# A change to a kernel

A Trainium2 kernel in raw Bass. Each change is traced through the code before it is run; then its result is given, and at the end why.

## The inputs

From the reference program:

~~~python
kernel_name = 'mk_gnn_preln_d1_gnn_r8_18fdc4'
~~~

The reference program's inputs, by name, type and shape:

~~~text
x: float32 [12500, 128]
src: int32 [400000]
dst: int32 [400000]
edge_attr_64: float32 [400000, 64]
L0_gnn_msg_w1: float32 [192, 128]
L0_gnn_msg_b1: float32 [128]
L0_gnn_msg_w2: float32 [128, 128]
L0_gnn_msg_b2: float32 [128]
L0_gnn_upd_w1: float32 [256, 128]
L0_gnn_upd_b1: float32 [128]
L0_gnn_upd_w2: float32 [128, 128]
L0_gnn_upd_b2: float32 [128]
~~~

## The kernel

This version passes the check below. Parts that the changes do not touch are left out, as marked.

~~~python
import itertools
import math
from contextlib import ExitStack
import concourse.bass as bass
from concourse import mybir
F32 = mybir.dt.float32
I32 = mybir.dt.int32
ALU = mybir.AluOpType
ACT = mybir.ActivationFunctionType
AX_X = mybir.AxisListType.X
P = 128
EDGES = 128
UNROLL = 5
PAIR = 8
PAIRS = 3
TILES_B = PAIRS * PAIR
SLOTS = 8
AHEAD = 5
SINGLE = (5, 6, 7, 1, 2, 3)
SINGLE_LATE = (5, 7, 2)
BATCH = 16
PARTS = 128 // BATCH
ROW_BYTES = 4 * 128
LEAD = 3
WINDOW = 80
WIDE = 256
EARLY = 3
ROWS = 4
BASES = 4
EPS = 1e-5
BACK = [1, 2, 2, 2, 2]
CREDIT = 6
def after(step, back=0):
    return step + (CREDIT + 1 - back)
def gnn_layer(nc, x, src, src_last, src_rows, dst_rows, dst_cols, attr, attr_last, w_src, w_attr, b_msg1, w_msg2_t, b_msg2, w_node, w_agg, b_upd1,
              w_upd2, b_upd2, out):
    N, D = x.shape
    BLOCKS = src.shape[0]
    K_ATTR = w_attr.shape[0]
    TILES_LAST = src_last.shape[1]
    ALL_TILES = BLOCKS * TILES_B + TILES_LAST
    LAST = BLOCKS
    PAIRS_LAST = -(-TILES_LAST // PAIR)
    CHUNKS = BLOCKS * PAIRS + PAIRS_LAST
    COLUMNS = PAIR // 2 * EDGES
    NP = N // (ROWS * UNROLL * 5)
    J = N // NP
    GROUPS = J // ROWS
    GBODIES = GROUPS // UNROLL
    BLOCK = UNROLL * ROWS
    GROUP = NP * ROWS
    WINDOWS = -(-N // WIDE)
    PADDED = max(WINDOWS * WIDE, N - 1 + WINDOW)
    ROUNDS = BLOCKS // SLOTS - 2
    FINAL = ROUNDS * SLOTS
    DP = dst_rows.shape[0]
    DT = dst_rows.shape[1] // EDGES
    CUT = [(0, NP // 16 * 16), (NP // 16 * 16, NP)]
    assert D == P and EARLY < SLOTS // 2 and TILES_LAST <= TILES_B and DP * DT >= ALL_TILES
    assert GROUPS % UNROLL == 0 and GBODIES > 4 and NP <= P and NP * J == N and UNROLL <= DT
    table = nc.dram_tensor("table", (N, D), F32, kind="Internal").ap()
    firsts = nc.dram_tensor("firsts", (1, DP * DT), F32, kind="Internal").ap()
    x_rows = x.rearrange("(g p r) d -> p g r d", p=NP, r=ROWS)
    out_rows = out.rearrange("(g p r) d -> p g r d", p=NP, r=ROWS)
    table_rows = table.rearrange("(g p r) d -> p g r d", p=NP, r=ROWS)
    FINISH = {}
    for g in range(GROUPS - 1):
        share = ((GROUP * (g + 1) + 60) / N) ** 0.5
        b = max(FINAL + g // 2, math.ceil(share * ALL_TILES / TILES_B) + 1)
        if b < BLOCKS:
            FINISH[g] = b
    REST = range(len(FINISH), GROUPS)
    assert FINAL in FINISH.values() and len(REST) <= 2
    with ExitStack() as ctx:
        def sb(name, shape, dt=F32):
            return ctx.enter_context(nc.sbuf_tensor(name, shape, dt))
        def ps(name, shape):
            return ctx.enter_context(nc.psum_tensor(name, shape, F32))
        def sem(name):
            return ctx.enter_context(nc.semaphore(name))
# ... lines 81 to 97 left out
        update = sb("update", [P, PADDED])
# ... lines 99 to 105 left out
        index = sb("index", [P, SLOTS, TILES_B], I32)
        rows = sb("rows", [P, SLOTS // 2, TILES_B, D])
        rows_late = x_all[:, 0:SLOTS // 2 * TILES_B * D].rearrange("p (s t d) -> p s t d", s=SLOTS // 2, t=TILES_B)
        attrs = sb("attrs", [2 * K_ATTR, 2, PAIRS * COLUMNS])
        NODE = UNROLL * ROWS
# ... lines 111 to 113 left out
        first_bc = space[:, 0:ALL_TILES]
        base_bc = space[:, ALL_TILES:ALL_TILES + CHUNKS]
        spot = ALL_TILES + CHUNKS
        stats = space[0:NP, spot:spot + BLOCK * 6].rearrange("p (b q) -> p b q", q=6)
        mean_sum, mean_gap, squares = (space[0:NP, spot + BLOCK * q:spot + BLOCK * (q + 1)] for q in (6, 7, 8))
        rstd = space[0:NP, spot + BLOCK * 9:spot + BLOCK * 9 + J]
        shift = space[0:NP, spot + BLOCK * 9 + J:spot + BLOCK * 9 + 2 * J]
        firsts_sb = sb("firsts_sb", [DP, DT])
        h_space = sb("h_space", [P, UNROLL * ROWS * D])
        iota_sb = space[:, 0:WIDE]
# ... lines 124 to 131 left out
        part = h_space[:, spot:spot + 2 * PAIRS * WINDOW].rearrange("p (s w) -> p s w", s=2)
        part_wide = h_space[:, spot:spot + WIDE]
        spot += 2 * PAIRS * WINDOW
        mask_sum = h_space[0:EDGES, spot:spot + 2 * PAIRS * WINDOW].rearrange("p (s w) -> p s w", s=2)
        assert PAIR * P <= 2 * ROWS * D and WIDE <= 2 * PAIRS * WINDOW
        h_t = attrs[:, :, :].rearrange("p s e -> p (s e)")[:, 0:UNROLL * ROWS * NP].rearrange("p (k e) -> p k e", k=UNROLL)
        table_out = rows[0:NP, SLOTS // 2 - 1].rearrange("p t d -> p (t d)")[:, 0:UNROLL * ROWS * D]\
            .rearrange("p (k r d) -> p k r d", k=UNROLL, r=ROWS)
        stats_early = sb("stats_early", [P, PAIR, 6])
        sum_early = sb("sum_early", [P, PAIR])
        gap_early = sb("gap_early", [P, PAIR])
        squares_early = sb("squares_early", [P, PAIR])
        rstd_early = sb("rstd_early", [P, EARLY * PAIRS, PAIR])
        shift_early = sb("shift_early", [P, EARLY * PAIRS, PAIR])
        rel = sb("rel", [P, PAIR])
        offsets = sb("offsets", list(src_rows.shape), I32)
        pre = ps("pre", [P, 2, 1024])
        seg = ps("seg", [P, 2, 512])
        spare = ps("spare", [P, 512])
        iota_ps = ps("iota_ps", [P, 512])
# ... lines 152 to 209 left out
        index_next_loaded = sem("index_next_loaded")
# ... lines 211 to 213 left out
        index_early_loaded = sem("index_early_loaded")
# ... lines 215 to 227 left out
        W_LOADS = [(w_src_sb[:, :], w_src), (w_node_sb[:, :], w_node), (b_msg1_bc[:, :], b_msg1.to_broadcast([P, D])),
                   (b_upd1_col[:, :], b_upd1)]
        W_LATE = [(w_msg2_t_sb[:, :], w_msg2_t), (b_msg2_col[:, :], b_msg2), (w_agg_sb[:, :], w_agg),
                  (w_attr_sb[0:K_ATTR, 0:D], w_attr), (w_attr_sb[K_ATTR:, D:], w_attr), (w_upd2_sb[:, :], w_upd2),
                  (b_upd2_bc[:, :], b_upd2.to_broadcast([P, D]))]
        def last_one(b):
            return isinstance(b, int) and b == LAST
        def tiles_of(b, q):
            return min(PAIR, TILES_LAST - q * PAIR) if last_one(b) else PAIR
        def pairs_of(b):
            return PAIRS_LAST if last_one(b) else PAIRS
        def pair_slot(j, q):
            return (j + q) % 2
        def columns(j, q, tiles):
            return pre[0:EDGES, pair_slot(j, q), 0:tiles * D]
        def slot_rows(j):
            return rows[0:EDGES, j] if j < SLOTS // 2 else rows_late[0:EDGES, j - SLOTS // 2]
        def block_of(i, j):
            return i * SLOTS + j
        def ahead(i, j, blocks=1):
            return (i, j + blocks) if j + blocks < SLOTS else (i + 1, j + blocks - SLOTS)
        def single(i, j):
            b = block_of(i, j)
            late = isinstance(i, int) and i - (j < SINGLE[0]) >= ROUNDS
            return j in (SINGLE_LATE if late else SINGLE) and (not isinstance(i, int) or i >= 1) and (not isinstance(b, int) or b < LAST)
        def singles(i, j):
            return sum(single(n, j) for n in range(1, i + 1)) if isinstance(i, int) else i
        def landings(i, j, q):
            full = 16 * PAIR
            if q < PAIRS - 1 or j not in SINGLE or (isinstance(i, int) and i == 0):
                return i * full + 16 * tiles_of(block_of(i, j), q)
            if isinstance(i, int):
                return i * full + 16 * tiles_of(block_of(i, j), q) - 16 * singles(i, j)
            return full + i * (full - 16)
        def gathers(i, j, q):
            return tiles_of(block_of(i, j), q) - (1 if q == PAIRS - 1 and single(i, j) else 0)
        table_bytes = table.bitcast(mybir.dt.uint8).rearrange("(a n) d -> a (n d)", a=1)
        fetches = itertools.count()
        def fetch_rows(engine, half, i, j, part, parts):
            late = isinstance(i, int) and i >= ROUNDS
            if late and half == 1:
                return
            each = PARTS if late else PARTS // 2
            tiles = SINGLE_LATE if late else SINGLE
            total = len(tiles) * each
            step = j * parts + part
            for m in range(step * total // (SLOTS * parts), (step + 1) * total // (SLOTS * parts)):
                n, k = divmod(m, each)
                s = tiles[n]
                round_of = i + 1 if s < SINGLE[0] else i
                if not single(round_of, s):
                    continue
                if k == 0:
                    engine.wait_ge(hidden_summed, (block_of(round_of, s) - SLOTS) * PAIRS + PAIRS)
                site = next(fetches)
                registers = [engine.alloc_register(f"row{e}_of_fetch{site}") for e in range(BATCH)]
                line = SINGLE.index(s) * PARTS + half * each + k
                engine.load(registers, offsets[line:line + 1, bass.ds((round_of - 1) * BATCH, BATCH)])
                for e in range(BATCH):
                    p = (half * each + k) * BATCH + e
                    offset = bass.RuntimeValue.of_register_unchecked(registers[e], min_val=0, max_val=(N - 1) * ROW_BYTES)
                    engine.dma_start(slot_rows(s)[p:p + 1, TILES_B - 1, :].bitcast(mybir.dt.uint8), table_bytes[:, bass.ds(offset, ROW_BYTES)])\
                        .then_inc(rows_landed[s], 16)
        def behind(i, j, blocks):
            return (i, j - blocks) if j >= blocks else (i - 1, j - blocks + SLOTS)
        def exists(i, j, q=0):
            b = block_of(i, j)
            return not isinstance(b, int) or 0 <= b < LAST or (b == LAST and q < PAIRS_LAST)
        def rounds_of(i):
            return range(min(SLOTS, LAST + 1 - i * SLOTS))
        def need(engine, semaphore, count):
            if not isinstance(count, int) or count > 0:
                engine.wait_ge(semaphore, count)
        block = ctx.enter_context(nc.Block())
        @block.sync
        def _(sp):
            sp.dma_start(index[0:EDGES, 0:EARLY, :], src[0:EARLY].rearrange("b p t -> p b t")).then_inc(index_early_loaded, 16)
            for k in range(UNROLL):
                sp.dma_start(x_nodes[0:CUT[0][1], k], x_rows[0:CUT[0][1], k]).then_inc(x_loaded[k], 16)
            sp.wait_ge(w_loaded, 16 * len(W_LOADS))
            for b, loaded in enumerate(x_block_loaded, 1):
                g, end = b * UNROLL, GROUPS if b == 3 else (b + 1) * UNROLL
                for p, q in CUT:
                    sp.dma_start(x_nodes[p:q, g:end], x_rows[p:q, g:end]).then_inc(loaded, 16)
            for tile, source in W_LATE:
                sp.dma_start(tile, source).then_inc(w_late_loaded, 16)
            sp.dma_start(offsets[:, :], src_rows).then_inc(row_index_loaded, 16)
            def load_index(i, j):
                b = block_of(i, j)
                if isinstance(b, int) and b == LAST:
                    sp.dma_start(index[0:EDGES, j, 0:TILES_LAST], src_last).then_inc(index_loaded[j], 16)
                else:
                    sp.dma_start(index[0:EDGES, j, :], src[bass.ds(b, 1)].rearrange("a p t -> p (a t)")).then_inc(index_loaded[j], 16)
            def store_table(i):
                for k in range(UNROLL):
                    g = i * UNROLL + k
                    sp.wait_ge(table_made, after(g))
                    for p, q in CUT:
                        sp.dma_start(table_rows[p:q, bass.ds(g, 1)].rearrange("p g r d -> p (g r) d"), table_out[p:q, k])\
                            .then_inc(table_stored[k], 16)
            store_table(0)
            sp.dma_start(index[0:EDGES, EARLY:SLOTS, :], src[EARLY:SLOTS].rearrange("b p t -> p b t")).then_inc(index_next_loaded, 16)
            sp.dma_start(dst_tiles, dst_rows).then_inc(dst_loaded, 16)
            store_table(1)
            with sp.Fori(2, GBODIES - 1) as i:
                store_table(i)
            sp.wait_ge(firsts_made, UNROLL)
            sp.dma_start(firsts[0].rearrange("(p t) -> p t", t=DT), firsts_sb[:, :]).then_inc(firsts_stored, 16)
            sp.dma_start(dst_sb, dst_cols).then_inc(cols_loaded, 16)
            sp.wait_ge(firsts_stored, 16)
            sp.dma_start(first_bc, firsts[:, 0:ALL_TILES].to_broadcast([P, ALL_TILES])).then_inc(firsts_loaded, 16)
            store_table(GBODIES - 1)
            def load_attr(i, j):
                b = block_of(i, j)
                need(sp, summed, b * PAIRS + (PAIRS - 2 * PAIRS))
                if last_one(b):
                    sp.dma_start(attrs[:, j % 2, 0:PAIRS_LAST * COLUMNS], attr_last).then_inc(attr_loaded[j % 2], 16)
                else:
                    sp.dma_start(attrs[:, j % 2], attr[bass.ds(b, 1)].rearrange("a f e -> f (a e)")).then_inc(attr_loaded[j % 2], 16)
            def load_block(i, j):
                b = block_of(i, j)
                nxt = ahead(i, j, AHEAD)
                if exists(*nxt) and not (isinstance(b, int) and b + AHEAD < SLOTS):
                    need(sp, summed, b * PAIRS + (PAIRS - (SLOTS - AHEAD) * PAIRS))
                    load_index(*nxt)
                load_attr(i, j)
                fetch_rows(sp, 0, i, j, 0, 1)
            sp.wait_ge(offsets_made, 1)
            for k in range(UNROLL):
                sp.wait_ge(table_stored[k], 16 * len(CUT) * GBODIES)
            sp.wait_ge(update_ready, after(GROUPS - 1))
            for j in range(SLOTS):
                load_block(0, j)
# ... lines 361 to 367 left out
        def _(pool):
            pool.memset(identity[:, :], 1.0).then_inc(pool_turns, 1)
            pool.wait_ge(pool_turns, 1)
            pool.affine_select(out=identity[:, :], in_=identity[:, :], compare_op=ALU.is_equal, fill=0.0, base=0,
                               pattern=[[-1, P]], channel_multiplier=1).then_inc(consts_made, 1)
            pool.memset(eps[:, :], EPS).then_inc(consts_made, 1)
            pool.iota(iota_sb, pattern=[[1, WIDE]], base=0, channel_multiplier=0,
                      allow_small_or_imprecise_dtypes=True).then_inc(iota_made, 1)
            def gather(source, j, tiles):
                for t in tiles:
                    pool.indirect_dma_start(slot_rows(j)[:, t, :], None, source, bass.IndirectOffsetOnAxis(index[0:EDGES, j, t:t + 1], 0))\
                        .then_inc(gathered[j][t // PAIR], 16)
            def gather_block(i, j):
                b = block_of(i, j)
                if isinstance(i, int) and i == 0:
                    pool.wait_ge(index_next_loaded, 16)
                else:
                    pool.wait_ge(index_loaded[j], i * 16)
                for q in range(pairs_of(b)):
                    if isinstance(b, int) and b < 2 * SLOTS:
                        need(pool, hidden_summed, (b - SLOTS) * PAIRS + (q + 1))
                    else:
                        pool.wait_ge(hidden_summed, b * PAIRS + (q + 1 - LEAD))
                    pool.sem_inc(pool_turns, 1)
                    gather(table, j, range(q * PAIR, q * PAIR + gathers(i, j, q)))
            pool.wait_ge(index_early_loaded, 16)
            for j in range(EARLY):
                gather(x, j, range(TILES_B))
            for k in range(UNROLL):
                pool.wait_ge(table_stored[k], 16 * len(CUT) * GBODIES)
            for j in range(EARLY, SLOTS):
                gather_block(0, j)
            for j in range(SLOTS):
                gather_block(1, j)
            with pool.Fori(2, ROUNDS) as i:
                for j in range(SLOTS):
                    gather_block(i, j)
            for i in range(ROUNDS, -(-(LAST + 1) // SLOTS)):
                for j in rounds_of(i):
                    gather_block(i, j)
        @block.tensor
        def _(pe):
            pe.wait_ge(w_loaded, 16 * len(W_LOADS))
            pe.wait_ge(consts_made, 2)
            def turn_h(g, k):
                pe.wait_ge(h_made, after(g))
                pe.wait_ge(h_t_made, after(g, BACK[k]))
                for r in range(ROWS):
                    last = pe.transpose(pre[:, k % 2, r * NP:(r + 1) * NP], h[:, k, r, :], identity[0:NP, 0:NP])
                last.then_inc(h_turned, 1)
# ... lines 418 to 427 left out
            def node_groups(i, last):
                for k in range(UNROLL):
                    if not last or k + 1 < UNROLL:
                        turn_h(i * UNROLL + (k + 1), (k + 1) % UNROLL)
                    node_products(i * UNROLL + k, k)
# ... lines 433 to 440 left out
            def attr_loaded_for(i, j):
                pe.wait_ge(attr_loaded[j % 2], (i * (SLOTS // 2) + j // 2) * 16 + 16)
            def attr_product(i, j, q, two, stop):
                start = q * COLUMNS + two * EDGES
                return pe.matmul(columns(j, q, PAIR)[:, two * 2 * D:(two + 1) * 2 * D], attrs[:, j % 2, start:start + EDGES],
                                 w_attr_sb[:, :], start=True, stop=stop)
            def attr_products(i, j, q):
                b = block_of(i, j)
                if q == 0:
                    attr_loaded_for(i, j)
                need(pe, summed, b * PAIRS + (q - 1))
                for two in range(-(-tiles_of(b, q) // 2)):
                    last = attr_product(i, j, q, two, True)
                last.then_inc(pre_ready, 1)
# ... lines 455 to 464 left out
            def turn_early(j, q):
                pe.wait_ge(early_normal, j * PAIRS + q + 1)
                need(pe, summed, j * PAIRS + q - 1)
                for t in range(PAIR):
                    last = pe.transpose(pre[:, pair_slot(j, q), t * P:t * P + EDGES], slot_rows(j)[:, q * PAIR + t, :],
                                        identity[0:EDGES, 0:EDGES])
                last.then_inc(early_turned, 1)
            def hidden_sums(i, j, q):
                b = block_of(i, j)
                s = b * PAIRS + q
                if q == 0:
                    pe.wait_ge(masks_made, b + 1)
                pe.wait_ge(relued, s + 1)
                if q == 0:
                    need(pe, part_copied, b - 1)
                tiles = tiles_of(b, q)
                for t in range(tiles):
                    last = pe.matmul(seg[:, j % 2, q * WINDOW:(q + 1) * WINDOW], slot_rows(j)[:, q * PAIR + t, :],
                                     mask[:, j % 2, q, t, :], start=(t == 0), stop=(t == tiles - 1))
                last.then_inc(hidden_summed, 1)
            def update_sums(i, j):
                if not exists(i, j):
                    return
                b = block_of(i, j)
                width = pairs_of(b) * WINDOW
                pe.wait_ge(part_copied, b + 1)
                pe.wait_ge(mask_sums_made, b + 1)
                need(pe, accumulated, b * PAIRS)
                finished = sum(1 for at in FINISH.values() if isinstance(b, int) and at < b + (2 if b < LAST - 2 else 3))
                need(pe, o_made, finished)
                pe.matmul(spare[:, 0:width], w_both[:, :], part[:, j % 2, 0:width], start=True, stop=False)
                pe.matmul(spare[:, 0:width], bias_both[0:EDGES, :], mask_sum[:, j % 2, 0:width], start=False, stop=True)\
                    .then_inc(seg_ready, 1)
            def wide_sums(i, j, q):
                b = block_of(i, j)
                s = b * PAIRS + q
                tiles = tiles_of(b, q)
                with pe.Fori(0, WINDOWS) as w:
                    if isinstance(b, int) and b > FINAL:
                        pe.wait_ge(wide_relued, s - FINAL * PAIRS - (PAIRS - 1))
                    else:
                        pe.wait_ge(relued, s + 1)
                    pe.wait_ge(wide_masks, s * WINDOWS + w + 1)
                    for t in range(tiles):
                        last = pe.matmul(seg[:, 0, 0:WIDE], slot_rows(j)[:, q * PAIR + t, :], mask_wide[:, t, :],
                                         start=(t == 0), stop=(t == tiles - 1))
                    last.then_inc(wide_summed, 1)
                    for t in range(tiles):
                        pe.matmul(spare[:, 0:WIDE], bias_both[0:EDGES, :], mask_wide[:, t, :], start=(t == 0), stop=False)
                    pe.wait_ge(wide_copied, s * WINDOWS + w + 1)
                    pe.matmul(spare[:, 0:WIDE], w_both[:, :], part_wide, start=False, stop=True).then_inc(wide_ready, 1)
                pe.wait_ge(wide_added, s * WINDOWS + WINDOWS)
                pe.sem_inc(hidden_summed, 1)
            def finish_group(g):
                pe.wait_ge(u_relued, g + 1)
                need(pe, o_made, g)
                for r in range(ROWS):
                    last = pe.matmul(spare[0:NP, r * D:(r + 1) * D], u[:, r, :], w_upd2_sb[:, :], start=True, stop=True)
                last.then_inc(o_ready, 1)
            def finish_groups(i, j):
                b = block_of(i, j)
                for g, at in FINISH.items():
                    if isinstance(b, int) and at == b:
                        pe.wait_ge(accumulated, (b - 1) * PAIRS)
                        finish_group(g)
            def edge_block(i, j, wide):
                for q in range(pairs_of(block_of(i, j))):
                    if wide:
                        attr_products(i, j, q)
                        wide_sums(i, j, q)
                    else:
                        nxt = (i, j, q + 2) if q == 0 else (*ahead(i, j), q - 1)
                        if exists(*nxt) and nxt[2] < pairs_of(block_of(*nxt[:2])):
                            attr_products(*nxt)
                        if q == 0:
                            update_sums(*behind(i, j, 2))
                        hidden_sums(i, j, q)
                if not wide:
                    finish_groups(i, j)
            def early_blocks(wide):
                steps = [(j, q) for j in range(EARLY) for q in range(PAIRS)]
                if wide:
                    for j, q in steps:
                        turn_early(j, q)
                        early_products(j, q)
                        wide_sums(0, j, q)
                    return
                turn_early(*steps[0])
                for s, (j, q) in enumerate(steps):
                    if s + 1 < len(steps):
                        turn_early(*steps[s + 1])
                    early_products(j, q)
                    if s >= 1:
                        hidden_sums(0, *steps[s - 1])
                        if steps[s - 1][1] == 0:
                            update_sums(0, steps[s - 1][0] - 2)
                attr_products(0, EARLY, 0)
                hidden_sums(0, *steps[-1])
                attr_products(0, EARLY, 1)
            def edge_loops(wide):
                early_blocks(wide)
                for j in range(EARLY, SLOTS):
                    edge_block(0, j, wide)
                with pe.Fori(1, ROUNDS) as i:
                    for j in range(SLOTS):
                        edge_block(i, j, wide)
                for i in range(ROUNDS, -(-(LAST + 1) // SLOTS)):
                    for j in rounds_of(i):
                        if wide or block_of(i, j) < LAST - 1:
                            edge_block(i, j, wide)
                if wide:
                    for g in range(GROUPS):
                        finish_group(g)
                    return
                one = divmod(LAST - 1, SLOTS)
                two = divmod(LAST, SLOTS)
                attr_products(*one, 2)
                update_sums(*behind(*one, 2))
                hidden_sums(*one, 0)
                attr_products(*two, 0)
                hidden_sums(*one, 1)
                finish_groups(*one)
                update_sums(*behind(*one, 1))
                for q in range(1, PAIRS_LAST):
                    hidden_sums(*(one, two)[(q + 1) // PAIRS], (q + 1) % PAIRS)
                    attr_products(*two, q)
                for q in range(PAIRS_LAST, PAIRS_LAST + 2):
                    hidden_sums(*(one, two)[(q + 1) // PAIRS], (q + 1) % PAIRS)
                update_sums(*one)
                update_sums(*two)
                for g in REST:
                    pe.wait_ge(accumulated, LAST * PAIRS + PAIRS_LAST)
                    finish_group(g)
# ... lines 598 to 608 left out
        def _(act):
# ... lines 610 to 617 left out
            def deviation(i):
                act.wait_ge(stats_made, i + 1)
                act.sem_inc(act_turns, 1)
                j = i * BLOCK
                act.activation(rstd[:, bass.ds(j, BLOCK)], squares[:, :], ACT.Sqrt,
                               scale=1.0 / D, bias=eps[0:NP, :]).then_inc(deviation_made, 1)
            def normalise(g, k):
                act.wait_ge(h_turned, after(g, UNROLL))
                act.sem_inc(act_turns, 1)
                for r in range(ROWS):
                    j = g * ROWS + r
                    last = act.activation(h[:, k, r, :], x_all[0:NP, bass.ds(j * D, D)],
                                          ACT.Relu, scale=rstd[:, bass.ds(j, 1)], bias=shift[:, bass.ds(j, 1)])
                last.then_inc(h_made, 1)
            def update_out(g, k):
                act.wait_ge(update_ready, after(g))
                act.sem_inc(act_turns, 1)
                act.activation(update[:, bass.ds(g * GROUP, GROUP)].rearrange("f (p r) -> f r p", r=ROWS),
                               pre[:, k % 2, 512:512 + ROWS * NP].rearrange("f (r p) -> f r p", r=ROWS), ACT.Identity,
                               bias=b_upd1_col[:, :]).then_inc(update_made, 1)
            def node_groups(i, last):
                for k in range(UNROLL):
                    if not last or k + 2 < UNROLL:
                        if k + 2 == UNROLL:
                            act.wait_ge(scales_made, i + 2)
                            act.sem_inc(act_turns, 1)
                        normalise(i * UNROLL + (k + 2), (k + 2) % UNROLL)
                    if not last and k == 2:
                        deviation(i + 1)
                    update_out(i * UNROLL + k, k)
# ... lines 648 to 654 left out
            node_groups(GBODIES - 1, True)
            def relu_hidden(i, j, q):
                b = block_of(i, j)
                hidden = slot_rows(j)[:, q * PAIR:q * PAIR + tiles_of(b, q), :].rearrange("p t d -> p (t d)")
                act.wait_ge(summed, b * PAIRS + (q + 1))
                act.activation(hidden, hidden, ACT.Relu).then_inc(relued, 1)
            def early_deviation_of(s):
                act.wait_ge(early_squares, s + 1)
                act.activation(rstd_early[0:EDGES, s, :], squares_early[0:EDGES, :], ACT.Sqrt, scale=1.0 / D, bias=eps[0:EDGES, :])\
                    .then_inc(early_deviation, 1)
            def early_normalise(s):
                j, q = divmod(s, PAIRS)
                act.wait_ge(early_scales, s + 1)
                for t in range(PAIR):
                    row = slot_rows(j)[:, q * PAIR + t, :]
                    last = act.activation(row, row, ACT.Relu, scale=rstd_early[0:EDGES, s, t:t + 1], bias=shift_early[0:EDGES, s, t:t + 1])
                last.then_inc(early_normal, 1)
            for s in range(2):
                early_deviation_of(s)
                early_normalise(s)
            for s in range(EARLY * PAIRS):
                if s + 2 < EARLY * PAIRS:
                    early_deviation_of(s + 2)
                relu_hidden(0, *divmod(s, PAIRS))
                if s + 2 < EARLY * PAIRS:
                    early_normalise(s + 2)
            def relu_block(i, j):
                for q in range(pairs_of(block_of(i, j))):
                    relu_hidden(i, j, q)
                    fetch_rows(act, 1, i, j, q, PAIRS)
            act.wait_ge(offsets_made, 1)
            for k in range(UNROLL):
                act.wait_ge(table_stored[k], 16 * len(CUT) * GBODIES)
            for j in range(EARLY, SLOTS):
                relu_block(0, j)
            with act.Fori(1, ROUNDS) as i:
                for j in range(SLOTS):
                    relu_block(i, j)
            def load_x(g):
                for p, q in CUT:
                    act.dma_start(x_final[g % 2][p:q], x_rows[p:q, g]).then_inc(x_again[g % 2], 16)
            def store_out(g):
                act.wait_ge(o_made, g + 1)
                for p, q in CUT:
                    act.dma_start(out_rows[p:q, g], x_final[g % 2][p:q]).then_inc(out_stored[g % 2], 16)
            def finish_group(g):
                if g >= 1:
                    store_out(g - 1)
                act.wait_ge(updates_in, g + 1)
                need(act, o_ready, g)
                act.activation(u, update[:, g * GROUP:(g + 1) * GROUP].rearrange("f (p r) -> f r p", r=ROWS), ACT.Relu)\
                    .then_inc(u_relued, 1)
                if 1 <= g < GROUPS - 1:
                    act.wait_ge(out_stored[(g - 1) % 2], 16 * len(CUT) * ((g - 1) // 2 + 1))
                    load_x(g + 1)
# ... lines 710 to 727 left out
        def _(dve):
# ... lines 729 to 741 left out
            def bound(piece):
                begin, end = piece * DT // UNROLL, (piece + 1) * DT // UNROLL
                dve.tensor_reduce(firsts_sb[:, begin:end],
                                  dst_tiles[:, begin * EDGES:end * EDGES].rearrange("p (t e) -> p t e", e=EDGES),
                                  AX_X, ALU.min).then_inc(firsts_made, 1)
            def statistics(i, k):
                for r in range(ROWS):
                    j = (i * UNROLL + k) * ROWS + r
                    last = dve.bn_stats(stats[:, k * ROWS + r, :],
                                        x_all[0:NP, bass.ds(j * D, D)])
                last.then_inc(stats_taken, 1)
# ... lines 753 to 763 left out
            def scales(i):
                dve.wait_ge(deviation_made, i + 1)
                block = rstd[:, bass.ds(i * BLOCK, BLOCK)]
                dve.reciprocal(block, block).then_inc(rstd_made, 1)
                dve.wait_ge(rstd_made, i + 1)
                dve.scalar_tensor_tensor(shift[:, bass.ds(i * BLOCK, BLOCK)], mean_sum[:, :], -0.5, block,
                                         ALU.mult, ALU.mult).then_inc(scales_made, 1)
            def h_t_out(g, k):
                dve.wait_ge(h_turned, after(g))
                dve.wait_ge(update_ready, after(g, UNROLL))
                dve.tensor_copy(h_t[:, k, :], pre[:, k % 2, 0:ROWS * NP]).then_inc(h_t_made, 1)
            def table_rows_out(i, k, first):
                if not first:
                    dve.wait_ge(table_stored[k], i * (16 * len(CUT)))
                dve.wait_ge(table_ready, i * UNROLL + (k + 1))
                dve.tensor_tensor(table_out[:, k], seg[0:NP, k % 2, :].rearrange("p (r d) -> p r d", r=ROWS),
                                  b_msg1_bc[0:NP, :].unsqueeze(1).to_broadcast([NP, ROWS, D]), ALU.add)\
                    .then_inc(table_made, 1)
            def node_groups(i, more, first=False, pieces=()):
                between = {0: (1, 3), 1: (1, 4), 2: (2, 0), 3: (2, 1), 4: (2, 2)}
                for k in range(UNROLL):
                    if more > 0 or k + 1 < UNROLL:
                        h_t_out(i * UNROLL + (k + 1), (k + 1) % UNROLL)
                    ahead, group = between[k]
                    if more >= ahead:
                        if first and k == 2:
                            dve.wait_ge(x_block_loaded[1], 16 * len(CUT))
                        statistics(i + ahead, group)
                        if k == 1:
                            join_statistics(i + 1)
                    for piece in pieces[k] if pieces else ():
                        bound(piece)
                    table_rows_out(i, k, first)
                    if more > 0 and k == 2:
                        scales(i + 1)
# ... lines 799 to 825 left out
            def shift_dst(op):
                given = dst_sb if op == ALU.subtract else dst_rel[0:EDGES, :]
                last = dve.tensor_tensor(dst_rel[0:EDGES, 0:full].rearrange("p (c t) -> p c t", t=PAIR),
                                         given[:, 0:full].rearrange("p (c t) -> p c t", t=PAIR),
                                         base_bc[0:EDGES, 0:whole].unsqueeze(2).to_broadcast([EDGES, whole, PAIR]), op)
                if rest:
                    last = dve.tensor_tensor(dst_rel[0:EDGES, full:ALL_TILES], given[:, full:ALL_TILES],
                                             base_bc[0:EDGES, whole:CHUNKS].to_broadcast([EDGES, rest]), op)
                last.then_inc(dve_step, 1)
# ... lines 835 to 837 left out
            dve.wait_ge(dve_step, 2)
            dve.tensor_reduce(rel_max[0:EDGES, :], dst_rel[0:EDGES, 0:ALL_TILES], AX_X, ALU.max).then_inc(rel_max_made, 1)
            dve.tensor_copy(base_row[:, 0:BLOCKS * BASES].rearrange("a (b c) -> a b c", c=BASES)[:, :, 0:PAIRS],
                            base_bc[0:1, 0:BLOCKS * PAIRS].rearrange("a (b c) -> a b c", c=PAIRS))
# ... lines 842 to 844 left out
            dve.tensor_reduce(span_max[:, 1:2], floor[:, :], AX_X, ALU.max).then_inc(dve_step, 1)
            def sum_rows(i, j, q):
                b = block_of(i, j)
                tiles = tiles_of(b, q)
                dve.wait_ge(pre_ready, b * PAIRS + (q + 1))
                hidden = slot_rows(j)[:, q * PAIR:q * PAIR + tiles, :]
                if isinstance(b, int) and b < EARLY:
                    dve.tensor_tensor(hidden, columns(j, q, tiles).rearrange("p (t d) -> p t d", t=tiles),
                                      b_msg1_bc[0:EDGES, :].unsqueeze(1).to_broadcast([EDGES, tiles, D]), ALU.add).then_inc(summed, 1)
                else:
                    dve.wait_ge(gathered[j][q], landings(i, j, q))
                    if q == PAIRS - 1 and single(i, j):
                        dve.wait_ge(rows_landed[j], singles(i, j) * (16 * P))
                    hidden = hidden.rearrange("p t d -> p (t d)")
                    dve.tensor_tensor(hidden, columns(j, q, tiles), hidden, ALU.add).then_inc(summed, 1)
            def early_statistics(s):
                j, q = divmod(s, PAIRS)
                dve.wait_ge(gathered[j][q], 16 * PAIR)
                for t in range(PAIR):
                    last = dve.bn_stats(stats_early[0:EDGES, t, :], slot_rows(j)[:, q * PAIR + t, :])
                last.then_inc(early_stats, 1)
                dve.wait_ge(early_stats, s + 1)
                _, mean_e, squares_e, _, mean_o, squares_o = (stats_early[0:EDGES, :, q] for q in range(6))
                dve.tensor_tensor(sum_early[0:EDGES, :], mean_e, mean_o, ALU.add).then_inc(early_joined, 1)
                dve.tensor_tensor(gap_early[0:EDGES, :], mean_e, mean_o, ALU.subtract).then_inc(early_joined, 1)
                dve.tensor_tensor(squares_early[0:EDGES, :], squares_e, squares_o, ALU.add).then_inc(early_joined, 1)
                dve.wait_ge(early_joined, s * 4 + 3)
                dve.tensor_tensor(gap_early[0:EDGES, :], gap_early[0:EDGES, :], gap_early[0:EDGES, :], ALU.mult).then_inc(early_joined, 1)
                dve.wait_ge(early_joined, s * 4 + 4)
                dve.scalar_tensor_tensor(squares_early[0:EDGES, :], gap_early[0:EDGES, :], D / 4.0, squares_early[0:EDGES, :], ALU.mult, ALU.add)\
                    .then_inc(early_squares, 1)
            def early_scales_of(s):
                dve.wait_ge(early_deviation, s + 1)
                dve.reciprocal(rstd_early[0:EDGES, s, :], rstd_early[0:EDGES, s, :]).then_inc(early_rstd, 1)
                dve.wait_ge(early_rstd, s + 1)
                dve.scalar_tensor_tensor(shift_early[0:EDGES, s, :], sum_early[0:EDGES, :], -0.5, rstd_early[0:EDGES, s, :], ALU.mult, ALU.mult)\
                    .then_inc(early_scales, 1)
            def move_early(j, q):
                dve.wait_ge(early_turned, j * PAIRS + q + 1)
                dve.tensor_copy(h_early_t[:, :, 0:EDGES], pre[:, pair_slot(j, q), :].rearrange("p (t e) -> p t e", t=PAIR)[:, :, 0:EDGES])\
                    .then_inc(early_moved, 1)
            def make_masks(i, j):
                b = block_of(i, j)
                tiles = TILES_LAST if last_one(b) else TILES_B
                need(dve, hidden_summed, (b - 1) * PAIRS)
                need(dve, mask_sums_made, b - 1)
                dve.tensor_tensor(mask[:, j % 2].rearrange("p c t w -> p (c t) w")[:, 0:tiles, :],
                                  iota[0:EDGES, 0:WINDOW].unsqueeze(1).to_broadcast([EDGES, tiles, WINDOW]),
                                  dst_rel[0:EDGES, bass.ds(b * TILES_B, tiles)].unsqueeze(2)
                                  .to_broadcast([EDGES, tiles, WINDOW]), ALU.is_equal).then_inc(masks_made, 1)
# ... lines 895 to 908 left out
            def copy_sums(i, j):
                if not exists(i, j):
                    return
                b = block_of(i, j)
                width = pairs_of(b) * WINDOW
                dve.wait_ge(hidden_summed, b * PAIRS + pairs_of(b))
                need(dve, seg_ready, b - 1)
                dve.tensor_copy(part[:, j % 2, 0:width], seg[:, j % 2, 0:width]).then_inc(part_copied, 1)
            sites = itertools.count()
            def accumulate(i, j):
# ... lines 919 to 931 left out
            def accumulate_wide(i, j, q):
                b = block_of(i, j)
                s = b * PAIRS + q
                tiles = tiles_of(b, q)
                dve.tensor_copy(rel[0:EDGES, 0:tiles], dst_rel[0:EDGES, bass.ds(b * TILES_B + q * PAIR, tiles)]).then_inc(rel_made, 1)
                with dve.Fori(0, WINDOWS) as w:
                    m = s * WINDOWS + w
# ... lines 939 to 944 left out
                    dve.wait_ge(wide_summed, m + 1)
                    dve.tensor_copy(part_wide, seg[:, 0, 0:WIDE]).then_inc(wide_copied, 1)
                    dve.wait_ge(wide_ready, m + 1)
                    place = update[:, bass.ds(w * WIDE, WIDE)]
                    dve.tensor_tensor(place, spare[:, 0:WIDE], place, ALU.add).then_inc(wide_added, 1)
                    dve.wait_ge(wide_added, m + 1)
            def relu_wide(i, j, q):
                b = block_of(i, j)
                hidden = slot_rows(j)[:, q * PAIR:q * PAIR + tiles_of(b, q), :].rearrange("p t d -> p (t d)")
                dve.wait_ge(summed, b * PAIRS + q + 1)
                dve.tensor_scalar(hidden, hidden, 0.0, None, ALU.max).then_inc(wide_relued, 1)
            def finish_group(g):
                dve.sem_inc(updates_in, 1)
                dve.wait_ge(x_again[g % 2], 16 * len(CUT) * (g // 2 + 1))
                dve.tensor_tensor(x_final[g % 2], x_final[g % 2], b_upd2_bc[0:NP, :].unsqueeze(1).to_broadcast([NP, ROWS, D]), ALU.add)\
                    .then_inc(x_biased, 1)
                dve.wait_ge(x_biased, g + 1)
                dve.wait_ge(o_ready, g + 1)
                dve.tensor_tensor(x_final[g % 2], spare[0:NP, 0:ROWS * D].rearrange("p (r d) -> p r d", r=ROWS), x_final[g % 2], ALU.add)\
                    .then_inc(o_made, 1)
            def finish_groups(i, j):
                b = block_of(i, j)
                for g, at in FINISH.items():
                    if isinstance(b, int) and at == b:
                        dve.wait_ge(accumulated, (b - 1) * PAIRS)
                        finish_group(g)
            def edge_block(i, j, wide):
                b = block_of(i, j)
                early = isinstance(b, int) and b < EARLY
                for q in range(pairs_of(b)):
                    s = b * PAIRS + q
                    if early:
                        move_early(j, q)
                    if not wide and q == 0:
                        make_masks(i, j)
                    if early and s + 2 < EARLY * PAIRS:
                        early_statistics(s + 2)
                    sum_rows(i, j, q)
                    if early and s + 2 < EARLY * PAIRS:
                        early_scales_of(s + 2)
                    if wide:
                        if isinstance(b, int) and b > FINAL:
                            relu_wide(i, j, q)
                        accumulate_wide(i, j, q)
                        continue
                    if q == 1:
                        sum_masks(*behind(i, j, 1))
                    if q == 2:
                        copy_sums(*behind(i, j, 1))
                        accumulate(*behind(i, j, 2))
                if not wide:
                    finish_groups(i, j)
            def edge_loops(wide):
                dve.wait_ge(row_index_loaded, 16)
                dve.tensor_scalar(out=offsets[:, :], in0=offsets[:, :], scalar1=float(ROW_BYTES), scalar2=None, op0=ALU.mult)\
                    .then_inc(offsets_made, 1)
                for j in range(SLOTS):
                    edge_block(0, j, wide)
                with dve.Fori(1, ROUNDS) as i:
                    for j in range(SLOTS):
                        edge_block(i, j, wide)
                for i in range(ROUNDS, -(-(LAST + 1) // SLOTS)):
                    for j in rounds_of(i):
                        if wide or block_of(i, j) < LAST - 1:
                            edge_block(i, j, wide)
                if wide:
                    for g in range(GROUPS):
                        finish_group(g)
                    return
                one = divmod(LAST - 1, SLOTS)
                two = divmod(LAST, SLOTS)
                make_masks(*one)
                for q in range(PAIRS):
                    if q < PAIRS - 1:
                        sum_rows(*one, q)
                    if q == 0:
                        sum_masks(*behind(*one, 1))
                        copy_sums(*behind(*one, 1))
                        accumulate(*behind(*one, 2))
                    if q == 1:
                        finish_groups(*one)
                make_masks(*two)
                sum_masks(*one)
                sum_rows(*one, PAIRS - 1)
                for q in range(PAIRS_LAST):
                    sum_rows(*two, q)
                accumulate(*behind(*one, 1))
                copy_sums(*one)
                sum_masks(*two)
                copy_sums(*two)
                accumulate(*one)
                accumulate(*two)
                dve.wait_ge(accumulated, LAST * PAIRS + PAIRS_LAST)
                for g in REST:
                    finish_group(g)
# ... lines 1040 to 1065 left out
def kernel(x, src, dst, edge_attr_64, L0_gnn_msg_w1, L0_gnn_msg_b1, L0_gnn_msg_w2, L0_gnn_msg_b2, L0_gnn_upd_w1,
# ... lines 1067 to 1070 left out
    x, src, dst, attr = (np.asarray(a) for a in (x, src, dst, edge_attr_64))
# ... lines 1072 to 1081 left out
    def filled(a, count, value):
        return np.concatenate([a, np.full((count - len(a),) + a.shape[1:], value, a.dtype)])
    src = filled(src, tiles * EDGES, 0)
# ... lines 1085 to 1107 left out
    args = {name[3:]: nc.dram_tensor(name, a.shape, mybir.dt.from_np(a.dtype), kind="ExternalInput").ap()
            for name, a in arrays.items()}
    out = nc.dram_tensor("out", (n, d), F32, kind="ExternalOutput").ap()
# ... lines 1111 to 1113 left out
~~~

## The check

Each version is built for the chip and then run in the instruction-level simulator with its race detector on. The run must end, and the outputs must be finite and agree with the reference within bounds. A version can fail by a data race, a semaphore race, a deadlock, NaN or inf, wrong values, a read of memory that it has not written, or a refusal by the build. The simulator fills memory that was never written with NaN and refuses most reads of bytes that still belong to an earlier tile.

## Change 1, to the kernel above

~~~diff
--- before.py
+++ after.py
@@ -25,6 +25,7 @@
 WINDOW = 80
 WIDE = 256
 EARLY = 3
+EARLY_CHUNKS = 10
 ROWS = 4
 BASES = 4
 EPS = 1e-5
@@ -56,7 +57,7 @@
     DP = dst_rows.shape[0]
     DT = dst_rows.shape[1] // EDGES
     CUT = [(0, NP // 16 * 16), (NP // 16 * 16, NP)]
-    assert D == P and EARLY < SLOTS // 2 and TILES_LAST <= TILES_B and DP * DT >= ALL_TILES
+    assert D == P and EARLY < SLOTS // 2 and EARLY * PAIRS < EARLY_CHUNKS < EARLY * PAIRS + PAIRS and TILES_LAST <= TILES_B and DP * DT >= ALL_TILES
     assert GROUPS % UNROLL == 0 and GBODIES > 4 and NP <= P and NP * J == N and UNROLL <= DT
     table = nc.dram_tensor("table", (N, D), F32, kind="Internal").ap()
     firsts = nc.dram_tensor("firsts", (1, DP * DT), F32, kind="Internal").ap()
@@ -135,14 +136,16 @@
         mask_sum = h_space[0:EDGES, spot:spot + 2 * PAIRS * WINDOW].rearrange("p (s w) -> p s w", s=2)
         assert PAIR * P <= 2 * ROWS * D and WIDE <= 2 * PAIRS * WINDOW
         h_t = attrs[:, :, :].rearrange("p s e -> p (s e)")[:, 0:UNROLL * ROWS * NP].rearrange("p (k e) -> p k e", k=UNROLL)
-        table_out = rows[0:NP, SLOTS // 2 - 1].rearrange("p t d -> p (t d)")[:, 0:UNROLL * ROWS * D]\
-            .rearrange("p (k r d) -> p k r d", k=UNROLL, r=ROWS)
+        table_first = sb("table_first", [P, ROWS, D])
+        table_rest = rows[0:NP, SLOTS // 2 - 1].rearrange("p t d -> p (t d)")[:, PAIR * D:PAIR * D + (UNROLL - 1) * ROWS * D]\
+            .rearrange("p (k r d) -> p k r d", k=UNROLL - 1, r=ROWS)
+        table_out = [table_first[0:NP]] + [table_rest[:, k] for k in range(UNROLL - 1)]
         stats_early = sb("stats_early", [P, PAIR, 6])
         sum_early = sb("sum_early", [P, PAIR])
         gap_early = sb("gap_early", [P, PAIR])
         squares_early = sb("squares_early", [P, PAIR])
-        rstd_early = sb("rstd_early", [P, EARLY * PAIRS, PAIR])
-        shift_early = sb("shift_early", [P, EARLY * PAIRS, PAIR])
+        rstd_early = sb("rstd_early", [P, EARLY_CHUNKS, PAIR])
+        shift_early = sb("shift_early", [P, EARLY_CHUNKS, PAIR])
         rel = sb("rel", [P, PAIR])
         offsets = sb("offsets", list(src_rows.shape), I32)
         pre = ps("pre", [P, 2, 1024])
@@ -244,6 +247,9 @@
             return rows[0:EDGES, j] if j < SLOTS // 2 else rows_late[0:EDGES, j - SLOTS // 2]
         def block_of(i, j):
             return i * SLOTS + j
+        def is_early(i, j, q):
+            b = block_of(i, j)
+            return isinstance(b, int) and b * PAIRS + q < EARLY_CHUNKS
         def ahead(i, j, blocks=1):
             return (i, j + blocks) if j + blocks < SLOTS else (i + 1, j + blocks - SLOTS)
         def single(i, j):
@@ -301,7 +307,7 @@
         block = ctx.enter_context(nc.Block())
         @block.sync
         def _(sp):
-            sp.dma_start(index[0:EDGES, 0:EARLY, :], src[0:EARLY].rearrange("b p t -> p b t")).then_inc(index_early_loaded, 16)
+            sp.dma_start(index[0:EDGES, 0:EARLY + 1, :], src[0:EARLY + 1].rearrange("b p t -> p b t")).then_inc(index_early_loaded, 16)
             for k in range(UNROLL):
                 sp.dma_start(x_nodes[0:CUT[0][1], k], x_rows[0:CUT[0][1], k]).then_inc(x_loaded[k], 16)
             sp.wait_ge(w_loaded, 16 * len(W_LOADS))
@@ -323,10 +329,10 @@
                     g = i * UNROLL + k
                     sp.wait_ge(table_made, after(g))
                     for p, q in CUT:
-                        sp.dma_start(table_rows[p:q, bass.ds(g, 1)].rearrange("p g r d -> p (g r) d"), table_out[p:q, k])\
+                        sp.dma_start(table_rows[p:q, bass.ds(g, 1)].rearrange("p g r d -> p (g r) d"), table_out[k][p:q])\
                             .then_inc(table_stored[k], 16)
             store_table(0)
-            sp.dma_start(index[0:EDGES, EARLY:SLOTS, :], src[EARLY:SLOTS].rearrange("b p t -> p b t")).then_inc(index_next_loaded, 16)
+            sp.dma_start(index[0:EDGES, EARLY + 1:SLOTS, :], src[EARLY + 1:SLOTS].rearrange("b p t -> p b t")).then_inc(index_next_loaded, 16)
             sp.dma_start(dst_tiles, dst_rows).then_inc(dst_loaded, 16)
             store_table(1)
             with sp.Fori(2, GBODIES - 1) as i:
@@ -384,6 +390,8 @@
                 else:
                     pool.wait_ge(index_loaded[j], i * 16)
                 for q in range(pairs_of(b)):
+                    if is_early(i, j, q):
+                        continue
                     if isinstance(b, int) and b < 2 * SLOTS:
                         need(pool, hidden_summed, (b - SLOTS) * PAIRS + (q + 1))
                     else:
@@ -391,8 +399,9 @@
                     pool.sem_inc(pool_turns, 1)
                     gather(table, j, range(q * PAIR, q * PAIR + gathers(i, j, q)))
             pool.wait_ge(index_early_loaded, 16)
-            for j in range(EARLY):
-                gather(x, j, range(TILES_B))
+            for s in range(EARLY_CHUNKS):
+                j, q = divmod(s, PAIRS)
+                gather(x, j, range(q * PAIR, (q + 1) * PAIR))
             for k in range(UNROLL):
                 pool.wait_ge(table_stored[k], 16 * len(CUT) * GBODIES)
             for j in range(EARLY, SLOTS):
@@ -529,6 +538,8 @@
                         finish_group(g)
             def edge_block(i, j, wide):
                 for q in range(pairs_of(block_of(i, j))):
+                    if is_early(i, j, q):
+                        continue
                     if wide:
                         attr_products(i, j, q)
                         wide_sums(i, j, q)
@@ -542,7 +553,7 @@
                 if not wide:
                     finish_groups(i, j)
             def early_blocks(wide):
-                steps = [(j, q) for j in range(EARLY) for q in range(PAIRS)]
+                steps = [divmod(s, PAIRS) for s in range(EARLY_CHUNKS)]
                 if wide:
                     for j, q in steps:
                         turn_early(j, q)
@@ -558,9 +569,10 @@
                         hidden_sums(0, *steps[s - 1])
                         if steps[s - 1][1] == 0:
                             update_sums(0, steps[s - 1][0] - 2)
-                attr_products(0, EARLY, 0)
+                attr_products(0, EARLY, 1)
                 hidden_sums(0, *steps[-1])
-                attr_products(0, EARLY, 1)
+                update_sums(0, EARLY - 2)
+                attr_products(0, EARLY, 2)
             def edge_loops(wide):
                 early_blocks(wide)
                 for j in range(EARLY, SLOTS):
@@ -672,15 +684,16 @@
             for s in range(2):
                 early_deviation_of(s)
                 early_normalise(s)
-            for s in range(EARLY * PAIRS):
-                if s + 2 < EARLY * PAIRS:
+            for s in range(EARLY_CHUNKS):
+                if s + 2 < EARLY_CHUNKS:
                     early_deviation_of(s + 2)
                 relu_hidden(0, *divmod(s, PAIRS))
-                if s + 2 < EARLY * PAIRS:
+                if s + 2 < EARLY_CHUNKS:
                     early_normalise(s + 2)
             def relu_block(i, j):
                 for q in range(pairs_of(block_of(i, j))):
-                    relu_hidden(i, j, q)
+                    if not is_early(i, j, q):
+                        relu_hidden(i, j, q)
                     fetch_rows(act, 1, i, j, q, PAIRS)
             act.wait_ge(offsets_made, 1)
             for k in range(UNROLL):
@@ -776,7 +789,7 @@
                 if not first:
                     dve.wait_ge(table_stored[k], i * (16 * len(CUT)))
                 dve.wait_ge(table_ready, i * UNROLL + (k + 1))
-                dve.tensor_tensor(table_out[:, k], seg[0:NP, k % 2, :].rearrange("p (r d) -> p r d", r=ROWS),
+                dve.tensor_tensor(table_out[k], seg[0:NP, k % 2, :].rearrange("p (r d) -> p r d", r=ROWS),
                                   b_msg1_bc[0:NP, :].unsqueeze(1).to_broadcast([NP, ROWS, D]), ALU.add)\
                     .then_inc(table_made, 1)
             def node_groups(i, more, first=False, pieces=()):
@@ -848,7 +861,7 @@
                 tiles = tiles_of(b, q)
                 dve.wait_ge(pre_ready, b * PAIRS + (q + 1))
                 hidden = slot_rows(j)[:, q * PAIR:q * PAIR + tiles, :]
-                if isinstance(b, int) and b < EARLY:
+                if is_early(i, j, q):
                     dve.tensor_tensor(hidden, columns(j, q, tiles).rearrange("p (t d) -> p t d", t=tiles),
                                       b_msg1_bc[0:EDGES, :].unsqueeze(1).to_broadcast([EDGES, tiles, D]), ALU.add).then_inc(summed, 1)
                 else:
@@ -970,17 +983,17 @@
                         finish_group(g)
             def edge_block(i, j, wide):
                 b = block_of(i, j)
-                early = isinstance(b, int) and b < EARLY
                 for q in range(pairs_of(b)):
+                    early = is_early(i, j, q)
                     s = b * PAIRS + q
                     if early:
                         move_early(j, q)
                     if not wide and q == 0:
                         make_masks(i, j)
-                    if early and s + 2 < EARLY * PAIRS:
+                    if early and s + 2 < EARLY_CHUNKS:
                         early_statistics(s + 2)
                     sum_rows(i, j, q)
-                    if early and s + 2 < EARLY * PAIRS:
+                    if early and s + 2 < EARLY_CHUNKS:
                         early_scales_of(s + 2)
                     if wide:
                         if isinstance(b, int) and b > FINAL:
~~~

### Trace

1. Hunks in order.
   - Constant `EARLY_CHUNKS = 10`, and an assert 9 < 10 < 12.
   - `table_out` becomes a list: new SBUF `table_first` [128,4,128] for k=0, and `table_rest` in slot 3 of `rows`, columns 1024 to 3071, for k=1..4.
   - `rstd_early` and `shift_early` grow from 9 to 10 chunks.
   - `is_early` is added.
   - SP: the early index load covers slots 0..3 and the next one slots 4..7; the table store reads `table_out[k][p:q]`.
   - Pool: early gathers run for chunks 0..9; `gather_block` skips early chunks.
   - PE: `edge_block` skips early chunks; `early_blocks` has ten steps and a new tail.
   - ACT: early loop to ten, `relu_block` skips the early chunk.
   - DVE: `table_out[k]`, and per-chunk `early` in `sum_rows` and `edge_block`.

2. Shapes of the table staging. Slot 3 of `rows` holds 24·128 = 3072 floats. `PAIR * D` = 1024, plus 4·4·128 = 2048, ends at 3072 exactly. `table_rest[:, k]` is [NP,4,128], as `table_first[0:NP]` is. The DVE add has matching [NP,4,128] operands, and the DMA destination "p (g r) d" with g=1 is [p,4,128]. Both shapes agree.

3. Does the early gather of chunk 9 hit live table bytes? It writes tiles 0..7 of slot 3, columns 0 to 1023. `table_rest` starts at 1024 and k=0 has moved to its own tensor. The ranges are disjoint. Chunks 10 and 11 write columns 1024 up, and Pool issues them after `pool.wait_ge(table_stored[k], 16 * len(CUT) * GBODIES)` for every k. The Trainium skill's DMA page says the full semaphore increment means the data has landed, so the store reads are over. Other views into slot 3 could only stand in omitted lines; none is printed.

4. Index bytes. Chunk 9 reads `index[:, 3, 0:8]`, loaded by the DMA that signals `index_early_loaded`, on which Pool waits before all early gathers. Chunks 10 and 11 read the same slot after that wait. The second load writes slots 4..7 only. Slot 3 is next overwritten at SP j=6, after `summed` ≥ 18+3−9 = 12, thus after block 3 is summed. Closed.

5. Gather counts. `gathered[3][0]` gets 8·16 = 128 from the early gathers, and `gather_block(0,3)` skips q=0, so the total stays 128. `early_statistics(9)` waits for 128. Round 1 expects `landings(1,3,0)` = 256, reached as before. The skipped `pool_turns` increment matters to no printed wait beyond `pool.wait_ge(pool_turns, 1)`.

6. PE order by hand. `pair_slot` is s mod 2. At s=8 PE runs `turn_early(3,0)`, waiting `early_normal` ≥ 10 and `summed` ≥ 8; bank pair 1 last held chunk 7, which is read when `summed` is 8. Then `early_products(2,2)`, `hidden_sums(2,1)`. At s=9: `early_products(3,0)`, `hidden_sums(2,2)`. The tail: `attr_products(0,3,1)` waits `summed` ≥ 9 and uses pair 0, last held by chunk 8. `hidden_sums(3,0)` follows, then `update_sums(0,1)`, then `attr_products(0,3,2)` with `summed` ≥ 10 on pair 1. `edge_block(0,3)` resumes at q=1 with `attr_products(0,4,0)`, then `hidden_sums(3,1)`. Each chunk gets one product, one hidden sum, and block 1 one update sum: the q=0 work that was skipped is done in the tail.

7. Does the lost `attr_loaded_for` matter? `attr_products(0,3,1)` has q=1 and does not wait for the attributes. The wait must come from `early_products(3,0)`, which is partly left out. It serves blocks 0, 1 and 2, whose attributes also arrive by `load_attr`, and takes j,q; its exact condition is not shown. SP loads block 3 after `summed` ≥ 6, which is reachable.

8. The ten-step pipeline on DVE and ACT. At DVE s=7: `move_early(2,1)`, `early_statistics(9)`, `sum_rows`, `early_scales_of(9)`. ACT at s=7 runs `early_deviation_of(9)`, then `relu_hidden` for chunk 7, then `early_normalise(9)`. DVE waits `early_deviation` ≥ 10 only after its `summed` increment 8, and ACT gives the deviation before waiting for it. PE is then waiting `early_normal` ≥ 10, which ACT gives. No cycle. Is `squares_early` overwritten too soon? DVE already waited `early_deviation` ≥ 9 at s=6. It is not.

9. DVE at s=9: `move_early` waits `early_turned` ≥ 10; `make_masks(0,3)` needs `hidden_summed` ≥ 6 and `mask_sums_made` ≥ 2. PE reaches 6 at iteration s=6, before it needs this mask. `sum_rows(3,0)` takes the early branch and adds `b_msg1`, which suits a gather from `x`; `pre_ready` ≥ 10 comes from `early_products(3,0)`. At q=1 `early` is false and the table path applies, with `gathered[3][1]` ≥ 128.

10. Could `update_sums(0,1)` block? It needs `part_copied` ≥ 2, `mask_sums_made` ≥ 2 and `accumulated` ≥ 3. Block 1's mask sum is at DVE s=7; `copy_sums(1)` and `accumulate(0)` are at s=8. `accumulate(0)` depends on `update_sums(0,0)`, issued by PE at s=7. All precede DVE chunk 10, so none waits on the later `attr_products(0,3,2)`. The body of `accumulate` is partly left out, but its position is unchanged.

11. PSUM `seg`: `hidden_sums(3,0)` starts bank 1 after `part_copied` ≥ 2, so block 1 has been copied; `masks_made` ≥ 4 comes from step 9. The preceding group in bank 0 is closed. No bank is shared with a live reader.

12. ACT: chunk 9's relu is in the early loop and `relu_block(0,3)` skips q=0, so `relued` counts stay in sequence, while `fetch_rows` keeps all three calls. `fetch_rows` for slot 3 still waits `hidden_summed` ≥ 12. The wide path: PE does `wide_sums(0,3,0)` in `early_blocks` and skips it in `edge_block`; DVE does `move_early`, `sum_rows` and `accumulate_wide` once. They match.

13. Space: growth is 2048 + 2·32 = 2112 bytes per partition. The total rests on omitted allocations and cannot be formed; a refusal remains possible.

14. Weighing: no fault was found. The riskiest new access is the early gather into slot 3 while table rows are staged there; the offset `PAIR * D` and the `table_stored` wait close it. The residual risks are the unseen attribute wait of step 7 and SBUF space. The forecast is a pass.

Verdict before the run: it passes the check (chance of passing: 81 in 100).

### Result

The version passed the check. It also gave the right result on a Trainium2 chip.

## Why change 1 passed

A near version failed with a data race:

~~~text
RaceCondition: Single-core race (core 0)
WRITE(rows) without proper synchronization with prior op READ(rows) that updates table_stored0 to 112, but this WRITE only waited on table_stored0 >= 0. Both are SDMA packets (numbered per (queue, engine) ring, over the whole run, in the order their producers registered them): prior is packets on HWDGE queue of SP (qSPDynamicHW) engines 0,1,2,3,4,5,6,7,8,9,10,11,12,13,14,15 (#52 on engine 0); current is packets on SWDGE queue 0 (qPoolDynamic) engines 0,1,2,3,4,5,6,7,8,9,10,11,12,13,14,15 (#72 on engine 0): different DMA queues, and nothing but a waited semaphore orders packets across queues. R [cut]
[cut]
~~~

From that version to this one:

~~~diff
--- before.py
+++ after.py
@@ -137,6 +137,8 @@
         assert PAIR * P <= 2 * ROWS * D and WIDE <= 2 * PAIRS * WINDOW
         h_t = attrs[:, :, :].rearrange("p s e -> p (s e)")[:, 0:UNROLL * ROWS * NP].rearrange("p (k e) -> p k e", k=UNROLL)
-        table_out = rows[0:NP, SLOTS // 2 - 1].rearrange("p t d -> p (t d)")[:, 0:UNROLL * ROWS * D]\
-            .rearrange("p (k r d) -> p k r d", k=UNROLL, r=ROWS)
+        table_first = sb("table_first", [P, ROWS, D])
+        table_rest = rows[0:NP, SLOTS // 2 - 1].rearrange("p t d -> p (t d)")[:, PAIR * D:PAIR * D + (UNROLL - 1) * ROWS * D]\
+            .rearrange("p (k r d) -> p k r d", k=UNROLL - 1, r=ROWS)
+        table_out = [table_first[0:NP]] + [table_rest[:, k] for k in range(UNROLL - 1)]
         stats_early = sb("stats_early", [P, PAIR, 6])
         sum_early = sb("sum_early", [P, PAIR])
@@ -328,5 +330,5 @@
                     sp.wait_ge(table_made, after(g))
                     for p, q in CUT:
-                        sp.dma_start(table_rows[p:q, bass.ds(g, 1)].rearrange("p g r d -> p (g r) d"), table_out[p:q, k])\
+                        sp.dma_start(table_rows[p:q, bass.ds(g, 1)].rearrange("p g r d -> p (g r) d"), table_out[k][p:q])\
                             .then_inc(table_stored[k], 16)
             store_table(0)
@@ -788,5 +790,5 @@
                     dve.wait_ge(table_stored[k], i * (16 * len(CUT)))
                 dve.wait_ge(table_ready, i * UNROLL + (k + 1))
-                dve.tensor_tensor(table_out[:, k], seg[0:NP, k % 2, :].rearrange("p (r d) -> p r d", r=ROWS),
+                dve.tensor_tensor(table_out[k], seg[0:NP, k % 2, :].rearrange("p (r d) -> p r d", r=ROWS),
                                   b_msg1_bc[0:NP, :].unsqueeze(1).to_broadcast([NP, ROWS, D]), ALU.add)\
                     .then_inc(table_made, 1)
~~~

The easiest place to break is slot 3 of `rows`, where the table rows are staged until SP has stored them. Chunk 9 is j=3, q=0. Pool now gathers it from `x` before its loop of `pool.wait_ge(table_stored[k], 16 * len(CUT) * GBODIES)`, into tiles 0 to 7, columns 0 to 1023.

In the near version `table_out` takes columns 0 to 2559 of that slot (5·4·128). Its k=0 piece is columns 0 to 511 and its k=1 piece 512 to 1023, both under the gather. The message names a WRITE(rows) on Pool's queue against an SP READ(rows) that takes `table_stored0` to 112, with only >= 0 waited. That is the seventh k=0 store, likely the first of the two `CUT` parts for body 3. The k=1 overlap follows from the code; the printed message does not name it.

The passing version puts k=0 into `table_first` and k=1 to 4 at `PAIR * D`, columns 1024 to 3071. Chunks 10 and 11, which write those columns, come after the `table_stored` waits. The rule is in the message, and the Trainium skill's DMA page agrees: only a waited semaphore orders DMAs on different queues.

The trace in hindsight. The forecast was right. Step 3 decided it: columns 0 to 1023 against a staging area starting at 1024, with the later chunks behind the full `table_stored` counts. That is the pair the near version's message names.

Recounted: 3072 columns, the slot 3 index reload at `summed` 12, `landings(1,3,0)` 256, the tail waits at 9 and 10, and growth of 2112 bytes. 

Step 7 rested on the left-out body of `early_products`, and step 10 partly on that of `accumulate`. Step 13 could not form the total. The result settles the doubts for this run: the kernel builds, fits, and its values are right, on the chip as well.

To carry over. When an early DMA gather is extended into a buffer that also stages other data for stores on a different DMA queue, compare its exact columns with every staged piece, and require either disjoint ranges or a wait on the full store semaphore before the gather is issued.
